# A change to a kernel

A Trainium2 kernel in raw Bass. Each change is traced through the code before it is run; then its result is given, and at the end why.

## The inputs

The reference program's inputs, by name, type and shape:

~~~text
x: float32 [4, 128, 64, 64]
L0_conv_Wq: float32 [128, 128]
L0_conv_bq: float32 [128]
L0_conv_Wk: float32 [128, 128]
L0_conv_bk: float32 [128]
L1_conv_w1: float32 [16, 128]
L1_conv_in_gamma: float32 [16]
L1_conv_in_beta: float32 [16]
L1_conv_w2: float32 [1152, 16]
L1_conv_b2: float32 [1152]
L2_conv_dw_w: float32 [128, 1, 7, 7]
L2_conv_dw_b: float32 [128]
L2_conv_ln_g: float32 [128]
L2_conv_ln_b: float32 [128]
L2_conv_w1: float32 [512, 128]
L2_conv_b1: float32 [512]
L2_conv_w2: float32 [128, 512]
L2_conv_b2: float32 [128]
L2_conv_ls: float32 [128]
L3_conv_offset_w: float32 [27, 128, 3, 3]
L3_conv_offset_b: float32 [27]
L3_conv_weight: float32 [128, 128, 3, 3]
L3_conv_bias: float32 [128]
L3_conv_gamma: float32 [128]
L3_conv_beta: float32 [128]
L3_conv_run_mean: float32 [128]
L3_conv_run_var: float32 [128]
~~~

## The kernel

This version passes the check below. Parts that the changes do not touch are left out, as marked.

~~~python
from contextlib import ExitStack
import concourse.bass as bass
from concourse import mybir
F32 = mybir.dt.float32
BF16 = mybir.dt.bfloat16
I32 = mybir.dt.int32
U32 = mybir.dt.uint32
ALU = mybir.AluOpType
ACT = mybir.ActivationFunctionType
AX = mybir.AxisListType
N, C, H, W = 4, 128, 64, 64
L = H * W
CH = 512
NCH = L // CH
ROWS = CH // W
T = L // 128
TB = CH // 128
PAD = 3
HP = H + 2 * PAD
K1 = 9
GROUP = C // 32
RED = C // 8
HID = 4 * C
FT = HID // 128
KT = 49
PE_TAPS = 24
DVE_TAPS = KT - PE_TAPS
NOFF = 27
TW = W + 2
TABLE = TW * TW
PATCH = 4 * C
# ... lines 32 to 37 left out
BQ, BK, DWB, LNG, LNB, B2, LS, BIAS, GAMMA, BETA, MEAN, VAR = range(12)
B1 = 12
L1B = B1 + FT
DWW = L1B + K1
NVEC = DWW + KT
ST_RING, PT_RING, Q_RING = 2, 4, 3
L1_PE = 4
def build(nc, x, wq, wk, l1w1, l1w2, l1gb, l2w1, l2w2, offw, offb, dcnw, vecs, out):
    ctx = ExitStack()
    with ctx:
        def sb(name, shape, dt=F32):
            return ctx.enter_context(nc.sbuf_tensor(name, shape, dt))
        def sem(name):
            return ctx.enter_context(nc.semaphore(name))
        attn_out = nc.dram_tensor("attn_out", [L, C], F32).ap()
        x3_store = nc.dram_tensor("x3_store", [C, L], F32).ap()
        table = nc.dram_tensor("patch_table", [TABLE, PATCH], F32).ap()
        wq_s, wk_s = sb("wq_s", [C, C]), sb("wk_s", [C, C])
        l1w1_s = sb("l1w1_s", [C, 128])
        l1w2_s = sb("l1w2_s", [128, K1, C], BF16)
# ... lines 58 to 64 stand in the diff
        dwl = sb("dwl", [C, KT])
        offb_s = sb("offb_s", [NOFF, 1])
        dcnw_s = sb("dcnw_s", [C, K1, C])
        vec = sb("vec", [C, NVEC])
        ident = sb("ident", [128, 128])
        identb = sb("identb", [128, 128], BF16)
        gavg = sb("gavg", [128, 128])
        cavg = sb("cavg", [128, 128])
        ones2 = sb("ones2", [128, 128], BF16)
        mhalf = sb("mhalf", [128, 1])
        eps = sb("eps", [128, 1])
        b1f = sb("b1f", [128, FT])
        lsb2 = sb("lsb2", [128, 1])
        bn = sb("bn", [128, 4])
        xcol = sb("xcol", [128, 4])
        icol = sb("icol", [128, 1], I32)
        x_cur = sb("x_cur", [C, L])
        xn = sb("xn", [C, HP, HP])
        regk = sb("regk", [C, L])
        regq = sb("regq", [C, L])
        xl = sb("xl", [C, HP, HP], BF16)
# ... lines 86 to 94 left out
        ob = sb("ob", [128, CH])
        osb = sb("osb", [128, 2, 2 * (C + 1)])
        xst = sb("xst", [C, 2, CH])
        G = sb("G", [128, 2, K1, PATCH])
        val = sb("val", [128, 2, K1, C])
        valt = sb("valt", [C, K1, CH])
# ... lines 101 to 103 left out
        idx = sb("idx", [128, T * K1], U32)
        ve4 = sb("ve4", [128, TB])
# ... lines 106 to 111 stand in the diff
        kl = regk[:].bitcast(BF16)[:, L:2 * L]
        xlf = xl[:].rearrange("p r w -> p (r w)").bitcast(F32)
# ... lines 114 to 121 stand in the diff
        WKN = T * K1
        om = regq[:, 0:T * NOFF].rearrange("p (t o) -> p t o", o=NOFF)
        wrk = [regq[:, T * NOFF + a * WKN:T * NOFF + (a + 1) * WKN].rearrange("p (t k) -> p t k", k=K1)
               for a in range(11)]
        t_sb = regq
        z_all = regq
        offw_s = regq[:, 0:K1 * NOFF].rearrange("p (k o) -> p k o", o=NOFF)
# ... lines 129 to 134 stand in the diff
        valb = val[:].rearrange("p a k c -> p (a k c)").bitcast(BF16)
        ptb = pt[:].rearrange("p a n -> p (a n)").bitcast(BF16)
        DIAG_VAL = 2 * K1 * C * 2 // 128
        def diag(k, part):
            q = 2 * k + part
# ... lines 140 to 142 left out
        psum = ctx.enter_context(nc.psum_tensor("bank", [128, 8, CH], F32))
        P = [psum[:, b, :] for b in range(8)]
        TAIL, TAIL_TR, TAIL_CV = (N - 1) * T, P[0:3], P[4:6]
        O, ST, MX, TR, AUX = P[0:2], P[2:4], P[4:6], P[6:8], P[7]
        def rows(c):
            return shifted(c, 0, 0)
        def shifted(c, dy, dx, image=None):
            image = xn if image is None else image
            if isinstance(c, int):
                r0 = PAD + ROWS * c + dy
                return image[:, r0:r0 + ROWS, PAD + dx:PAD + dx + W]
            return image[:, bass.ds(c * ROWS + (PAD + dy), ROWS), PAD + dx:PAD + dx + W]
# ... lines 155 to 157 left out
        def cols(t, c, w=CH):
            if isinstance(c, int):
                return t[:, c * w:(c + 1) * w]
            return t[:, bass.ds(c * w, w)]
# ... lines 162 to 174 left out
        def tile_at(step, offset):
            for j in range(T):
# ... lines 177 to 182 stand in the diff
            return ap.rearrange("p (r w) -> p r w", w=W)
        def wait_alone(eng, semaphore, value):
            if not isinstance(value, int):
                value = eng.to_reg(value)
# ... lines 187 to 193 stand in the diff
            "st_rdy exp_done pv_done xst_rdy xft_ps xs_done xres_in o_evac ob_done r_out r_in "
            "t_ps t_ev in_ve in_pow in_ready relu_rdy tl_rdy l1w l1p l1s l1a l1f "
            "diag_rdy dwp y_rdy ln_m ln_d ln_sq ln_v ln_ve ln_rs ln_dg ln_bc z_rdy hp gl mo me xa "
            "oc_ps oc_ev ot_ps ot_ev xs_rdy xt_ps xt_ev om_rdy em_rdy grid_rdy idx_rdy x3_out tbl_w "
            "gat0 gat1 gat2 gat3 val_rdy tr_ps tr_ev conv_ps res_rdy xr_in fin fin_out tail_ps").split()}
# ... lines 199 to 203 left out
        WEIGHTS = len(weights) + len(weights5)
        block = ctx.enter_context(nc.Block())
        @block.sync
        def _(sp):
            sp.sem_inc(s["fin_out"], 16)
            sp.dma_start(x_cur[:], x[0]).then_inc(s["x_in"], 16)
            for dst, src in weights:
                sp.dma_start(dst, src).then_inc(s["w_in"], 16)
            wait_alone(sp, s["pool_setup"], 1)
            for dst, src in weights5:
                sp.dma_start(dst, src).then_inc(s["w_in"], 16)
            tab = table.rearrange("(y x) e -> y x e", x=TW)
            edge = (0, TW - 2, TW - 1)
# ... lines 217 to 222 stand in the diff
                sp.dma_start(xres.rearrange("p (t c) -> p t c", c=C), src).then_inc(s["xres_in"], 16)
            def attention_store(n, i):
                sp.wait_ge(s["ob_done"], NCH * n + i + 1)
                dst = attn_out.rearrange("(i t p) c -> i p t c", t=TB, p=128)[i]
                sp.dma_start(dst, ob[:].rearrange("p (t c) -> p t c", c=C)).then_inc(s["r_out"], 16)
# ... lines 228 to 230 left out
            def dcn_load(g):
                sp.dma_start(xr[:], cols(x3_store, g)).then_inc(s["xr_in"], 16)
            def dcn_store(m, g):
                Gb = m * NCH + g
                sp.wait_ge(s["fin"], Gb + 1)
                dst = out[m] if isinstance(m, int) else out[bass.ds(m, 1)].rearrange("a c l -> (a c) l")
                sp.dma_start(cols(dst, g), fo[:]).then_inc(s["fin_out"], 16)
                if g + 1 < NCH:
                    dcn_load(g + 1)
            def sample(n, dcn, more):
                if dcn:
                    dcn_load(0)
                    wait_alone(sp, s["idx_rdy"], n)
                residual_rows(n, 0)
                for i in range(NCH):
                    if i + 1 < NCH:
                        sp.wait_ge(s["xs_done"], NCH * n + i + 1)
# ... lines 248 to 253 stand in the diff
                            wait_alone(sp, s["val_rdy"], T * n + 2)
                        wait_alone(sp, s["r_out"], 16 * (NCH * n + i))
                        attention_load(n, 0, C - C // NCH)
                    if dcn:
# ... lines 258 to 260 left out
                wait_alone(sp, s["r_out"], 16 * NCH * (n + 1))
                attention_load(n, C - C // NCH, C)
                wait_alone(sp, s["xa"], NCH * (n + 1) + 2)
                sp.wait_ge(s["fin"], NCH * n)
# ... lines 265 to 270 left out
                for half in range(2):
                    wait_alone(sp, s["xt_ev"], NCH * n + (half + 1) * NCH // 2 + 2)
                    for cy in range(2):
                        for cx in range(2):
                            for h in range(2):
                                y0 = h + 1 - cy
                                a0 = y0 // 2 + half * T // 2
                                dst = tb[y0 % 2, 1 - cx:1 - cx + W, a0:a0 + T // 2,
# ... lines 279 to 293 left out
            wait_alone(sp, s["tbl_w"], 256 * N)
            wait_alone(sp, s["fin_out"], 16 * NCH * N + 16)
        @block.tensor
        def _(pe):
            mm = nc.tensor.matmul
# ... lines 299 to 325 stand in the diff
            def value_transposes(n, c):
# ... lines 327 to 329 left out
                for t in range(TB):
                    last = nc.tensor.transpose(O[c % 2][:, t * 128:(t + 1) * 128],
                                               xst[:, c % 2, t * 128:(t + 1) * 128], ident[:])
                last.then_inc(s["vt_ps"], 1)
# ... lines 334 to 339 stand in the diff
                        pe.wait_ge(s["mx_red"], STEPS * n + at - 2)
                    mm(P[4 + at % 3], qh[:, t * 128:(t + 1) * 128], kh[:, mc * CH:(mc + 1) * CH],
                       start=True, stop=True).then_inc(s["mx_ps"], 1)
            def max_scores(n, at):
                i, st = at // T, at % T
# ... lines 345 to 348 left out
                mc = st % NCH
                mm(MX[at % 2], qh[:, q0:q0 + 128], kh[:, mc * CH:(mc + 1) * CH], start=True, stop=True)\
                    .then_inc(s["mx_ps"], 1)
            def shift_rows(n, i):
# ... lines 353 to 357 left out
                dst = AUX.bitcast(BF16)
# ... lines 359 to 415 left out
            def attention(n, dcn):
# ... lines 417 to 436 left out
                for at in range(STEPS):
# ... lines 438 to 446 left out
                    if r == Q_NEXT and i + 2 < NCH:
# ... lines 448 to 453 stand in the diff
                            if j is not None:
                                dcn_transposes(n - 1, j, part)
                            j = tile_at(at, 14 + part)
                            if j is not None:
                                dcn_conv(n - 1, j, part)
                weigh_values(n, STEPS - 1)
            def layer1(n):
                wait_alone(pe, s["gn_xn"], 4 * (4 * n + 2))
# ... lines 462 to 497 left out
            def layer2(n):
# ... lines 499 to 501 left out
                def step(c, u, conv=True, norm=True, result=True):
# ... lines 503 to 543 left out
                    if norm:
                        pe.wait_ge(s["z_rdy"], B + 2)
                        for f in range(FT):
                            pe.wait_ge(s["gl"], FT * (B - 1) + f + 1)
# ... lines 548 to 550 left out
                wait_alone(pe, s["xl_rdy"], 8 * n + 2)
                step(1, 1, result=False)
                wait_alone(pe, s["xl_rdy"], 8 * n + 4)
                with pe.Fori(1, NCH // 2) as j:
                    for u in range(2):
                        step(j * 2 + u, u)
# ... lines 557 to 600 stand in the diff
            def tail_transposes(j):
# ... lines 602 to 622 left out
        def _(act):
            A = nc.scalar.activation
            act.sem_inc(s["tr_ev"], 1)
            act.sem_inc(s["gl"], 2)
# ... lines 627 to 646 stand in the diff
            def shift_copy(n, i):
                act.wait_ge(s["sh_ps"], NCH * n + i + 1)
                A(m2[0:2, i % 2, :], AUX.bitcast(BF16)[0:2, 0:CH], ACT.Copy).then_inc(s["m_rdy"], 1)
            def input_copy(n, i):
# ... lines 651 to 655 left out
                A(as_rows(xst[:, 0, :]), rows(i), ACT.Copy).then_inc(s["xst_rdy"], 1)
# ... lines 657 to 680 left out
            def dcn_result(m, j):
# ... lines 682 to 684 left out
                A(fo[:, j % TB * 128:(j % TB + 1) * 128], TR[0][:, 384:512], ACT.Relu, bias=bn[:, 3:4],
                  scale=bn[:, 2:3]).then_inc(s["res_rdy"], 1)
            def attention(n, dcn):
# ... lines 688 to 692 left out
                for c in range(NCH):
                    act.wait_ge(s["k_ps"], NCH * n + c + 1)
# ... lines 695 to 705 stand in the diff
                    i, r = at // T, at % T
# ... lines 707 to 756 left out
            def layer2(n):
                wait_alone(act, s["l1f"], NCH * (n + 1) + 2)
                def step(c, u, norm=True, result=True):
# ... lines 760 to 766 left out
                    if norm:
                        act.wait_ge(s["ln_rs"], B)
                        act.wait_ge(s["z_rdy"], B)
                        for t in range(TB):
                            last = A(slots[:, L2DG + (1 - u), t * 128:(t + 1) * 128], ident[:], ACT.Copy,
                                     scale=rs4[:, t:t + 1])
# ... lines 773 to 778 left out
                    if norm:
                        act.wait_ge(s["mo"], B)
                        for f in range(FT):
                            act.wait_ge(s["hp"], FT * (B - 1) + f + 1)
# ... lines 783 to 785 left out
                with act.Fori(1, NCH // 2) as j:
                    for u in range(2):
                        step(j * 2 + u, u)
# ... lines 789 to 814 stand in the diff
                sample(n, True)
            def tail_corner(j):
                act.wait_ge(s["val_rdy"], TAIL + j + 1)
                act.wait_ge(gathered(j), landed(N - 1, j))
# ... lines 819 to 845 left out
        def _(dve):
# ... lines 847 to 850 left out
            dve.sem_inc(s["l1f"], 2)
            dve.sem_inc(s["y_rdy"], 2)
            dve.sem_inc(s["ln_d"], 1)
            dve.sem_inc(s["xa"], 2)
            dve.sem_inc(s["ot_ev"], 2)
            dve.sem_inc(s["xt_ev"], 2)
            v.memset(offb2[:], 0.0)
            v.memset(offwb[:], 0.0)
            v.memset(ones2[:], 0.0)
            v.memset(m2[:], 0.0)
            v.memset(cavg[:], 1.0 / C)
# ... lines 862 to 926 stand in the diff
                    dve.wait_ge(s["xh_rdy"], 4 * hi + h + 1)
                    v.tensor_tensor(xl[:, r, PAD:PAD + W], xn[:, r, PAD:PAD + W], xh[:, r, PAD:PAD + W],
                                    ALU.subtract).then_inc(s["xl_rdy"], 1)
            def q_low(n, i):
                dve.wait_ge(s["q_rdy"], NCH * n + i + 1)
                v.scalar_tensor_tensor(cols(ql, i % Q_RING), AUX, vec[:, BQ:BQ + 1], cols(qh, i % Q_RING),
                                       ALU.add, ALU.subtract).then_inc(s["ql_rdy"], 1)
# ... lines 934 to 941 left out
            def first_maximum(n, at):
                dve.wait_ge(s["mx_ps"], STEPS * n + at + 1)
                mc, t = at // TB, at % TB
                v.reduce_max(mxc[:, t, mc:mc + 1], P[4 + at % 3], AX.X).then_inc(s["mx_red"], 1)
            def max_reduce(n, at):
                dve.wait_ge(s["mx_ps"], STEPS * n + at + 1)
                t, mc = at % T // NCH, at % NCH
# ... lines 949 to 988 left out
            def attention(n, dcn):
# ... lines 990 to 999 left out
                for at in range(STEPS):
# ... lines 1001 to 1005 left out
                    if r == X_SUM:
# ... lines 1007 to 1012 stand in the diff
                            if j is not None:
                                interpolate(n - 1, j, part)
                        j = tile_at(at, 20)
                        if j is not None and j % TB == TB - 1:
# ... lines 1017 to 1063 left out
            def layer2(n):
                def step(c, u, conv=True, norm=True, result=True):
# ... lines 1066 to 1099 left out
                    if conv:
# ... lines 1101 to 1103 left out
                        v.tensor_tensor(cols(y_all, c), a, b, ALU.add).then_inc(s["y_rdy"], 1)
# ... lines 1105 to 1109 left out
                with dve.Fori(1, NCH // 2) as j:
                    for u in range(2):
                        step(j * 2 + u, u)
# ... lines 1113 to 1128 stand in the diff
                wait_alone(dve, s["grid_rdy"], n + 1)
                low = []
# ... lines 1131 to 1161 left out
                v.tensor_tensor(ly, ly, wrk[6], ALU.mult)
                dve.drain()
                for corner, (a, b) in enumerate(((hy, hx), (hy, lx), (ly, hx), (ly, lx))):
                    v.tensor_tensor(w4[:, :, corner * K1:(corner + 1) * K1], a, b, ALU.mult)
# ... lines 1166 to 1183 stand in the diff
                sample(n, True)
            indices(N - 1)
            def tail_interpolate(j):
                dve.wait_ge(s["c0_rdy"], TAIL + j + 1)
                for corner in range(1, 4):
                    if corner > 1:
                        dve.drain()
                    for k in range(K1):
                        src = patches(j, k)[:, corner * C:(corner + 1) * C]
                        dst = val[:, j % 2, k, :]
# ... lines 1194 to 1203 left out
        def _(pool):
# ... lines 1205 to 1212 left out
            g.memset(fold[:], 0.0)
            g.memset(slots[:, 0, :], 0.0)
            g.iota(icol[:], pattern=[[0, 1]], base=0, channel_multiplier=1)
# ... lines 1216 to 1223 stand in the diff
            g.affine_select(out=gv, in_=gv, compare_op=ALU.is_ge, fill=0.0, base=0,
                            pattern=[[-GROUP, C // GROUP], [0, GROUP]], channel_multiplier=1)
            pool.drain()
            g.affine_select(out=gv, in_=gv, compare_op=ALU.is_ge, fill=0.0, base=GROUP - 1,
# ... lines 1228 to 1239 stand in the diff
                    wait_alone(pool, s["k_rdy"], NCH * n + c + 1)
                    g.tensor_copy(kh[:, piece], xst[:, c % 2, :]).then_inc(s["kh_rdy"], 1)
                    pool.drain()
                    g.tensor_tensor(kl[:, piece], xst[:, c % 2, :], kh[:, piece], ALU.subtract)\
                        .then_inc(s["kl_rdy"], 1)
            def layer1(n):
                wait_alone(pool, s["in_ve"], n + 1)
                g.tensor_tensor(isc[:, 3:4], isc[:, 2:3], mhalf[:], ALU.pow).then_inc(s["in_pow"], 1)
                g.memset(xlf.bitcast(U32)[:, 0:2 * PATCH + CH], 0)
                g.memset(vtf.bitcast(U32)[:, 0:HP * HP // 2], 0).then_inc(s["xh_zero"], 1)
                for c in range(NCH):
                    p, part = prod[c % 3], pool_part[:, c % 2, :]
# ... lines 1252 to 1267 left out
            def layer3_prepare(n):
# ... lines 1269 to 1272 left out
                pool.sem_inc(s["grid_rdy"], 1)
            def gathers(m, j):
                for k in range(K1):
                    g.indirect_dma_start(
                        out=patches(j, k), out_offset=None, in_=table[:],
# ... lines 1278 to 1285 stand in the diff
                    for j in range(T):
                        if j == TB - 1:
                            wait_alone(pool, s["gn_xn"], 4 * (4 * n + 1))
# ... lines 1289 to 1299 stand in the diff
                sample(n, True)
            wait_alone(pool, s["idx_rdy"], N)
            wait_alone(pool, s["tbl_w"], 256 * N)
            wait_alone(pool, s["x3_out"], 16 * N)
# ... lines 1304 to 1306 left out
def kernel(**inputs):
# ... lines 1308 to 1311 left out
    col = lambda v: v.reshape(-1, C).T
# ... lines 1313 to 1340 left out
~~~

## The check

Each version is built for the chip and then run in the instruction-level simulator with its race detector on. The run must end, and the outputs must be finite and agree with the reference within bounds. A version can fail by a data race, a semaphore race, a deadlock, NaN or inf, wrong values, a read of memory that it has not written, or a refusal by the build. The simulator fills memory that was never written with NaN and refuses most reads of bytes that still belong to an earlier tile.

## Change 1, to the kernel above

~~~diff
--- before.py
+++ after.py
@@ -58,7 +58,7 @@
         l1gb_s = sb("l1gb_s", [128, 2])
         l2w1_s = sb("l2w1_s", [C, HID])
         l2w2_s = sb("l2w2_s", [C, FT, C])
-        offwb = sb("offwb", [C, K1, 128], BF16)
+        offwb = sb("offwb", [C, K1, 2, 32], BF16)
         fold = sb("fold", [128, NOFF])
         offb2 = sb("offb2", [128, 1])
         dwh = sb("dwh", [C, KT], BF16)
@@ -106,6 +106,7 @@
         rs4 = sb("rs4", [128, TB])
         bst = sb("bst", [128, NCH, 6])
         gst = sb("gst", [128, 8])
+        gx = sb("gx", [128, N, 8])
         ist = sb("ist", [128, NCH, 6])
         isc = sb("isc", [128, 6])
         kh = regk[:].bitcast(BF16)[:, 0:L]
@@ -114,8 +115,9 @@
         xres = xlf[:, 2 * PATCH:2 * PATCH + CH]
         tb = regk[:].bitcast(BF16)[:, 0:L]
         pool_part = regk[:, L // 2:L // 2 + 2 * CH].rearrange("p (u n) -> p u n", u=2)
-        w2st = regk[:, 0:K1 * C].rearrange("p (k c) -> p k c", c=C)
-        w2rest = regk[:, K1 * C:2 * K1 * C].rearrange("p (k c) -> p k c", c=C)
+        valtf = valt[:].rearrange("p k n -> p (k n)")
+        w2st = valtf[:, 0:K1 * C].rearrange("p (k c) -> p k c", c=C)
+        w2rest = valtf[:, K1 * C:2 * K1 * C].rearrange("p (k c) -> p k c", c=C)
         vtf = vt[:].rearrange("p t c -> p (t c)")
         xh = vtf.bitcast(BF16)[:, 0:HP * HP].rearrange("p (r w) -> p r w", w=HP)
         y_all = regk
@@ -129,6 +131,7 @@
         om54 = val[:].rearrange("p a k c -> p (a k c)")[:, 0:2 * CH].rearrange("p (u n) -> p u n", u=2)
         xt = valt[:].rearrange("p k n -> p (k n)")[:, 0:T * C]
         slots = G[:].rearrange("p a k n -> p (a k) n")
+        x_ahead = [G[:].rearrange("p a k n -> p (a k n)")[:, b * L:(b + 1) * L] for b in range(2)]
         prod = [G[:, 0], G[:, 1], valt]
         L2Y, L2SQ, L2DG, L2O = 0, 4, 6, 8
         hid = valt[:, 0:2 * FT, :].rearrange("p (u f) n -> p u f n", f=FT)
@@ -177,6 +180,12 @@
                 if begin(j) + offset == step:
                     return j
             return None
+        def ahead(q):
+            return 40 + 50 * (q - 1)
+        def norm_index(n, stage):
+            return N + 3 * n + stage - 1 if stage else n
+        def image_quarter(c):
+            return min(3, (ROWS * c + ROWS) // (H // 4))
         def not_first(n):
             return not (isinstance(n, int) and n == 0)
         def as_rows(ap):
@@ -187,7 +196,7 @@
                 eng.wait_ge(semaphore, 1)
             eng.wait_ge(semaphore, value)
         s = {name: sem(name) for name in (
-            "w_in pool_setup dve_setup pe_setup b2_rows b2_in bn_ve bn_pow zeroed "
+            "w_in pool_setup dve_early dve_setup pe_setup b2_rows b2_in xg_in bn_ve bn_pow zeroed "
             "x_in gn_stats gn_grp gn_dev gn_ve gn_pow gn_ready gn_xn "
             "k_ps k_rdy kh_rdy kl_rdy vt_ps vt_rdy c0_rdy ql_rdy xh_zero xh_rdy xl_rdy offw_rdy "
             "q_ps q_rdy mx_ps mx_red mh_rdy sh_ps m_rdy "
@@ -217,6 +226,8 @@
             for q, part in enumerate([tab[a] for a in edge] + [tab[:, a, :] for a in edge]):
                 sp.dma_start(part, slots[0:TW, 0, :]).then_inc(s["zeroed"], 16)
                 sp.wait_ge(s["zeroed"], 16 * (q + 1))
+            for q in range(1, 3):
+                sp.dma_start(x_ahead[(q - 1) % 2], x[q]).then_inc(s["xg_in"], 16)
             def residual_rows(n, i):
                 src = x[n] if isinstance(n, int) else x[bass.ds(n, 1)].rearrange("o c l -> (o c) l")
                 src = src.rearrange("(i t a) (q c) -> i (a q) t c", t=TB, a=TB, c=C)[i]
@@ -248,6 +259,9 @@
                         residual_rows(n, i + 1)
                     if i < TB:
                         attention_store(n, i)
+                    if not dcn and i == 1:
+                        sp.wait_ge(s["gn_stats"], norm_index(1, 0) + 1)
+                        sp.dma_start(x_ahead[0], x[3]).then_inc(s["xg_in"], 16)
                     if i == NCH - 1:
                         wait_alone(sp, s["gn_xn"], 4 * (4 * n + 1))
                         if dcn:
@@ -299,27 +313,36 @@
             pe.sem_inc(s["tr_ps"], 4)
             for name in ("mo", "xt_ps", "ot_ps"):
                 pe.sem_inc(s[name], 2)
-            pe.wait_ge(s["w_in"], 16 * WEIGHTS)
-            pe.wait_ge(s["pool_setup"], 1)
-            for f in range(FT):
-                last = mm(P[0][:, f:f + 1], l2w1_s[:, f * 128:(f + 1) * 128], vec[:, LNB:LNB + 1],
-                          start=True, stop=True)
-            last.then_inc(s["pe_setup"], 1)
-            nc.tensor.transpose(P[1][0:K1, 0:C], vec[:, L1B:L1B + K1], ident[:]).then_inc(s["pe_setup"], 1)
-            pe.wait_ge(s["dve_setup"], 1)
+            def group_norm_first(gi, bank, g):
+                pe.wait_ge(s["gn_stats"], gi + 1)
+                mm(bank[:, 0:1], gavg[:], g[:, 0:1], start=True, stop=True).then_inc(s["gn_grp"], 1)
+            def group_norm_second(gi, bank, g):
+                pe.wait_ge(s["gn_dev"], gi + 1)
+                mm(bank[:, 0:1], gavg[:], g[:, 3:4], start=True, stop=True).then_inc(s["gn_grp"], 1)
             def group_norm(gi):
-                pe.wait_ge(s["gn_stats"], gi + 1)
-                mm(O[0][:, 0:1], gavg[:], gst[:, 0:1], start=True, stop=True).then_inc(s["gn_grp"], 1)
-                pe.wait_ge(s["gn_dev"], gi + 1)
-                mm(O[1][:, 0:1], gavg[:], gst[:, 3:4], start=True, stop=True).then_inc(s["gn_grp"], 1)
+                group_norm_first(gi, O[0], gst)
+                group_norm_second(gi, O[1], gst)
+            def setup():
+                pe.wait_ge(s["w_in"], 16 * WEIGHTS)
+                for f in range(FT):
+                    last = mm(TR[0][:, f:f + 1], l2w1_s[:, f * 128:(f + 1) * 128], vec[:, LNB:LNB + 1],
+                              start=True, stop=True)
+                last.then_inc(s["pe_setup"], 1)
+                nc.tensor.transpose(TR[1][0:K1, 0:C], vec[:, L1B:L1B + K1], ident[:]).then_inc(s["pe_setup"], 1)
+                pe.wait_ge(s["dve_early"], 1)
+                pe.wait_ge(s["b2_rows"], 1)
             def q_project(n, i):
-                if i == 1:
+                if i == 0 and n:
+                    pe.wait_ge(s["xt_ev"], NCH * n + 2)
+                elif i == 1:
                     pe.wait_ge(s["ql_rdy"], NCH * n + 1)
                 elif i > 1:
                     pe.wait_ge(s["xs_done"], NCH * n + i - 1)
                 mm(AUX, wq_s[:], rows(i), start=True, stop=True).then_inc(s["q_ps"], 1)
             def key_chunk(n, c):
                 wait_alone(pe, s["gn_xn"], 16 * n + c // 2 + 1)
+                if c == 0 and n:
+                    pe.wait_ge(s["oc_ev"], NCH * n + 2)
                 if c >= 2:
                     pe.wait_ge(s["k_rdy"], NCH * n + c - 1)
                 mm(ST[c % 2], wk_s[:], rows(c), start=True, stop=True).then_inc(s["k_ps"], 1)
@@ -334,6 +357,10 @@
             def first_maxima(n, mc):
                 pe.wait_ge(s["kh_rdy"], NCH * n + mc + 1)
                 pe.wait_ge(s["q_rdy"], NCH * n + 1)
+                if mc == 0 and n:
+                    pe.wait_ge(s["ot_ev"], NCH * n + 2)
+                elif mc == 0:
+                    pe.wait_ge(s["dve_setup"], 1)
                 for t in range(TB):
                     at = TB * mc + t
                     if at >= 3:
@@ -448,6 +475,12 @@
                         q_project(n, i + 2)
                     if r == SHIFT and i + 1 < NCH:
                         shift_rows(n, i + 1)
+                    if not dcn:
+                        for q in range(1, N):
+                            if at == ahead(q) + 20:
+                                group_norm_first(norm_index(q, 0), TR[0], gx[:, q, :])
+                            if at == ahead(q) + 23:
+                                group_norm_second(norm_index(q, 0), TR[0], gx[:, q, :])
                     if dcn:
                         for part in range(3):
                             j = tile_at(at, 11 + part)
@@ -557,44 +590,48 @@
                 step(NCH, 0, conv=False)
                 step(NCH + 1, 1, conv=False, norm=False)
             def layer3_prepare(n):
-                def two_chunks(j):
-                    for u in range(2):
-                        c = j * 2 + u
-                        pe.wait_ge(s["oc_ev"], NCH * n + c + 1)
-                        for k in range(K1):
-                            dy, dx = k // 3 - 1, k % 3 - 1
-                            mm(as_rows(ST[u][:]), offwb[:, k, :], shifted(c, dy, dx, xh),
-                               start=(k == 0), stop=False)
-                            last = mm(as_rows(ST[u][:]), offwb[:, k, :], shifted(c, dy, dx, xl),
-                                      start=False, stop=(k == K1 - 1))
-                        last.then_inc(s["oc_ps"], 1)
-                    for u in range(2):
-                        c = j * 2 + u
-                        pe.wait_ge(s["xs_rdy"], NCH * n + c + 1)
-                        pe.wait_ge(s["xt_ev"], NCH * n + c + 1)
-                        for t in range(TB):
-                            last = nc.tensor.transpose(TR[u][:, t * 128:(t + 1) * 128],
-                                                       xst[:, u, t * 128:(t + 1) * 128], ident[:])
-                        last.then_inc(s["xt_ps"], 1)
-                        wait_alone(pe, s["oc_ev"], NCH * n + c + 1 + 2)
-                        wait_alone(pe, s["ot_ev"], NCH * n + c + 1)
-                        for t in range(TB):
-                            last = mm(MX[u][:, t * NOFF:(t + 1) * NOFF], om54[:, u, t * 128:(t + 1) * 128],
-                                      fold[:], start=True, stop=True)
-                        last.then_inc(s["ot_ps"], 1)
-                with pe.Fori(0, NCH // 2 - 1) as j:
-                    wait_alone(pe, s["xl_rdy"], 8 * n + 6 + j)
-                    two_chunks(j)
-                two_chunks(NCH // 2 - 1)
+                def offsets(c):
+                    pe.wait_ge(s["xl_rdy"], 8 * n + 4 + image_quarter(c) + 1)
+                    pe.wait_ge(s["oc_ev"], NCH * n + c + 1)
+                    for at in range(3 * K1):
+                        k, (part, image) = at // 3, ((0, xh), (0, xl), (1, xh))[at % 3]
+                        col = 32 * (at % 4)
+                        last = mm(as_rows(ST[c % 2][col:col + 32, :]), offwb[:, k, part, :],
+                                  shifted(c, k // 3 - 1, k % 3 - 1, image),
+                                  start=(at < 4), stop=(at >= 3 * K1 - 4), skip_group_check=True)
+                    last.then_inc(s["oc_ps"], 1)
+                def image_rows(c):
+                    pe.wait_ge(s["xs_rdy"], NCH * n + c + 1)
+                    pe.wait_ge(s["xt_ev"], NCH * n + c + 1)
+                    for t in range(TB):
+                        last = nc.tensor.transpose(TR[c % 2][:, t * 128:(t + 1) * 128],
+                                                   xst[:, c % 2, t * 128:(t + 1) * 128], ident[:])
+                    last.then_inc(s["xt_ps"], 1)
+                def offset_rows(c):
+                    pe.wait_ge(s["oc_ev"], NCH * n + c + 1 + 2)
+                    pe.wait_ge(s["ot_ev"], NCH * n + c + 1)
+                    for t in range(TB):
+                        last = mm(MX[c % 2][:, t * NOFF:(t + 1) * NOFF], om54[:, c % 2, t * 128:(t + 1) * 128],
+                                  fold[:], start=True, stop=True)
+                    last.then_inc(s["ot_ps"], 1)
+                for c in range(NCH):
+                    offsets(c)
+                    image_rows(c)
+                    if c:
+                        offset_rows(c - 1)
+                offset_rows(NCH - 1)
             def sample(n, dcn):
-                group_norm(4 * n)
+                if n == 0:
+                    group_norm(norm_index(0, 0))
+                    setup()
                 attention(n, dcn)
-                group_norm(4 * n + 1)
+                group_norm(norm_index(n, 1))
                 layer1(n)
-                group_norm(4 * n + 2)
+                group_norm(norm_index(n, 2))
                 layer2(n)
-                group_norm(4 * n + 3)
+                group_norm(norm_index(n, 3))
                 layer3_prepare(n)
+            pe.wait_ge(s["pool_setup"], 1)
             sample(0, False)
             for n in range(1, N):
                 sample(n, True)
@@ -627,20 +664,19 @@
             act.sem_inc(s["me"], 2)
             act.sem_inc(s["ln_ve"], 1)
             act.sem_inc(s["oc_ev"], 2)
-            act.wait_ge(s["w_in"], 16 * WEIGHTS)
-            act.wait_ge(s["pool_setup"], 1)
-            act.wait_ge(s["b2_rows"], 1)
-            for row in range(96, 99):
-                act.dma_start(w2st[row:row + 1], xst[0:K1, 0, 0:C]).then_inc(s["b2_in"], 16)
-            act.wait_ge(s["dve_setup"], 1)
-            def group_norm(gi, parts=False):
+            def group_norm(gi, g, parts=False):
                 act.wait_ge(s["gn_ready"], gi + 1)
                 for h in range(4):
                     r = H // 4
                     src = as_rows(x_cur[:, h * r * W:(h + 1) * r * W])
                     for image, done in ((xn, "gn_xn"), (xh, "xh_rdy")) if parts else ((xn, "gn_xn"),):
                         A(image[:, PAD + h * r:PAD + (h + 1) * r, PAD:PAD + W], src, ACT.Identity,
-                          bias=gst[:, 6:7], scale=gst[:, 5:6]).then_inc(s[done], 1)
+                          bias=g[:, 6:7], scale=g[:, 5:6]).then_inc(s[done], 1)
+            def bias_rows():
+                act.wait_ge(s["b2_rows"], 1)
+                for row in range(96, 99):
+                    act.dma_start(w2st[row:row + 1], ob[0:K1, 0:C]).then_inc(s["b2_in"], 16)
+                act.wait_ge(s["w_in"], 16 * WEIGHTS)
             def q_evacuate(n, i):
                 act.wait_ge(s["q_ps"], NCH * n + i + 1)
                 A(cols(qh, i % Q_RING), AUX, ACT.Identity, bias=vec[:, BQ:BQ + 1]).then_inc(s["q_rdy"], 1)
@@ -695,11 +731,15 @@
                     if c >= 2:
                         act.wait_ge(s["vt_ps"], NCH * n + c - 1)
                         act.wait_ge(s["kl_rdy"], NCH * n + c - 1)
+                    elif n:
+                        act.wait_ge(s["xt_ps"], NCH * n + 2)
                     A(xst[:, c % 2, :], ST[c % 2], ACT.Identity, bias=vec[:, BK:BK + 1])\
                         .then_inc(s["k_rdy"], 1)
                     if c:
                         values(c - 1)
                 values(NCH - 1)
+                if n == 0:
+                    act.wait_ge(s["dve_setup"], 1)
                 q_evacuate(n, 1)
                 shift_copy(n, 0)
                 for at in range(STEPS):
@@ -789,26 +829,36 @@
                 step(NCH, 0)
                 step(NCH + 1, 1, norm=False)
             def layer3_prepare(n):
-                wait_alone(act, s["gn_xn"], 4 * (4 * n + 4))
-                with act.Fori(0, NCH // 2) as j:
-                    for u in range(2):
-                        c = j * 2 + u
-                        act.wait_ge(s["xt_ps"], NCH * n + c + 1)
-                        A(as_rows(xst[:, u, :]), rows(c), ACT.Copy).then_inc(s["xs_rdy"], 1)
-                        act.wait_ge(s["oc_ps"], NCH * n + c + 1)
-                        act.wait_ge(s["ot_ps"], NCH * n + c + 1)
-                        A(om54[:, u, :], ST[u][:], ACT.Identity, bias=offb2[:]).then_inc(s["oc_ev"], 1)
+                def image_copy(c):
+                    act.wait_ge(s["xt_ps"], NCH * n + c + 1)
+                    act.wait_ge(s["gn_xn"], 16 * n + 12 + image_quarter(c) + 1)
+                    A(as_rows(xst[:, c % 2, :]), rows(c), ACT.Copy).then_inc(s["xs_rdy"], 1)
+                def offset_evacuate(c):
+                    act.wait_ge(s["oc_ps"], NCH * n + c + 1)
+                    act.wait_ge(s["ot_ps"], NCH * n + c + 1)
+                    A(om54[:, c % 2, :], ST[c % 2], ACT.Identity, bias=offb2[:]).then_inc(s["oc_ev"], 1)
+                image_copy(0)
+                for c in range(NCH):
+                    if c + 1 < NCH:
+                        image_copy(c + 1)
+                    offset_evacuate(c)
                 act.wait_ge(s["om_rdy"], n + 1)
                 A(wrk[6], om[:, :, 18:27], ACT.Exp, scale=-1.0).then_inc(s["em_rdy"], 1)
             def sample(n, dcn):
-                group_norm(4 * n)
+                if n:
+                    act.wait_ge(s["x_in"], 16 * (n + 1))
+                    act.wait_ge(s["xl_rdy"], 8 * n)
+                    group_norm(norm_index(n, 0), gx[:, n, :])
+                else:
+                    group_norm(0, gst)
+                    bias_rows()
                 attention(n, dcn)
-                group_norm(4 * n + 1)
+                group_norm(norm_index(n, 1), gst)
                 layer1(n)
                 act.wait_ge(s["xh_zero"], n + 1)
-                group_norm(4 * n + 2, parts=True)
+                group_norm(norm_index(n, 2), gst, parts=True)
                 layer2(n)
-                group_norm(4 * n + 3, parts=True)
+                group_norm(norm_index(n, 3), gst, parts=True)
                 layer3_prepare(n)
             sample(0, False)
             for n in range(1, N):
@@ -862,65 +912,92 @@
             v.memset(eps[:], 1e-5)
             dve.drain()
             v.memset(ones2[0:2, :], 1.0)
-            dve.wait_ge(s["w_in"], 16 * WEIGHTS)
             dve.wait_ge(s["pool_setup"], 1)
             v.memset(l1gb_s[96:99, 1:2], 1.0)
             v.tensor_copy(identb[:], ident[:])
-            dve.wait_ge(s["pe_setup"], 2)
-            v.tensor_copy(xst[0:K1, 0, 0:C], P[1][0:K1, 0:C]).then_inc(s["b2_rows"], 1)
             v.tensor_copy(xcol[:, 0:1], icol[:])
-            v.tensor_copy(offb2[0:NOFF, :], offb_s[:])
-            v.tensor_copy(offwb[:, :, 0:NOFF], offw_s)
-            v.tensor_copy(dwh[:], vec[:, DWW:DWW + KT])
             dve.drain()
-            v.tensor_tensor(offwb[:, :, NOFF:2 * NOFF], offw_s, offwb[:, :, 0:NOFF], ALU.subtract)
-            dve.wait_ge(s["b2_in"], 48)
-            v.tensor_copy(l1w2_s[:], w2st)
-            dve.drain()
-            v.tensor_tensor(w2rest, w2st, l1w2_s[:], ALU.subtract)
-            dve.drain()
-            v.tensor_copy(l1w2_s[:], w2rest)
-            dve.drain()
-            v.tensor_tensor(l1w2_s[64:128], w2rest[64:128], l1w2_s[64:128], ALU.subtract)
-            dve.drain()
-            v.tensor_copy(l1w2_s[96:98], w2rest[96:98])
-            dve.drain()
-            v.tensor_copy(l1w2_s[96:97], w2st[96:97])
-            v.tensor_copy(l1w2_s[0:RED], w2st[0:RED])
-            v.tensor_copy(l1w2_s[32:32 + RED], w2st[32:32 + RED])
-            v.tensor_tensor(dwl[:], vec[:, DWW:DWW + KT], dwh[:], ALU.subtract)
-            v.tensor_scalar(bn[:, 0:1], vec[:, VAR:VAR + 1], 1e-5, None, ALU.add).then_inc(s["bn_ve"], 1)
-            v.tensor_tensor(lsb2[:], vec[:, LS:LS + 1], vec[:, B2:B2 + 1], ALU.mult)
-            v.tensor_tensor(b1f[:], P[0][:, 0:FT], vec[:, B1:B1 + FT], ALU.add)
-            v.tensor_scalar(l2w1_s[:], l2w1_s[:], vec[:, LNG:LNG + 1], None, ALU.mult)
-            dve.wait_ge(s["bn_pow"], 1)
-            v.tensor_scalar(bn[:, 2:3], bn[:, 1:2], vec[:, GAMMA:GAMMA + 1], None, ALU.mult)
-            v.tensor_tensor(bn[:, 0:1], vec[:, BIAS:BIAS + 1], vec[:, MEAN:MEAN + 1], ALU.subtract)
             v.tensor_scalar(xcol[:, 1:2], xcol[:, 0:1], float(W), None, ALU.is_ge)
             dve.drain()
-            v.scalar_tensor_tensor(bn[:, 3:4], bn[:, 0:1], bn[:, 2:3], vec[:, BETA:BETA + 1], ALU.mult, ALU.add)
             v.scalar_tensor_tensor(xcol[:, 2:3], xcol[:, 1:2], -float(W), xcol[:, 0:1], ALU.mult, ALU.add)
             dve.drain()
-            dve.sem_inc(s["dve_setup"], 1)
-            def chunk_stats(c):
+            dve.sem_inc(s["dve_early"], 1)
+            def setup():
+                dve.wait_ge(s["pe_setup"], 2)
+                v.tensor_copy(ob[0:K1, 0:C], TR[1][0:K1, 0:C]).then_inc(s["b2_rows"], 1)
+                v.tensor_scalar(bn[:, 0:1], vec[:, VAR:VAR + 1], 1e-5, None, ALU.add).then_inc(s["bn_ve"], 1)
+                v.tensor_copy(offb2[0:NOFF, :], offb_s[:])
+                v.tensor_copy(offwb[:, :, 0, 0:NOFF], offw_s)
+                v.tensor_copy(dwh[:], vec[:, DWW:DWW + KT])
+                dve.drain()
+                v.tensor_tensor(offwb[:, :, 1, 0:NOFF], offw_s, offwb[:, :, 0, 0:NOFF], ALU.subtract)
+                v.tensor_tensor(dwl[:], vec[:, DWW:DWW + KT], dwh[:], ALU.subtract)
+                v.tensor_tensor(lsb2[:], vec[:, LS:LS + 1], vec[:, B2:B2 + 1], ALU.mult)
+                v.tensor_tensor(b1f[:], TR[0][:, 0:FT], vec[:, B1:B1 + FT], ALU.add)
+                v.tensor_scalar(l2w1_s[:], l2w1_s[:], vec[:, LNG:LNG + 1], None, ALU.mult)
+                dve.wait_ge(s["bn_pow"], 1)
+                v.tensor_scalar(bn[:, 2:3], bn[:, 1:2], vec[:, GAMMA:GAMMA + 1], None, ALU.mult)
+                v.tensor_tensor(bn[:, 0:1], vec[:, BIAS:BIAS + 1], vec[:, MEAN:MEAN + 1], ALU.subtract)
+                dve.drain()
+                v.scalar_tensor_tensor(bn[:, 3:4], bn[:, 0:1], bn[:, 2:3], vec[:, BETA:BETA + 1],
+                                       ALU.mult, ALU.add)
+                dve.wait_ge(s["b2_in"], 48)
+                v.tensor_copy(l1w2_s[:], w2st)
+                dve.drain()
+                v.tensor_tensor(w2rest, w2st, l1w2_s[:], ALU.subtract)
+                dve.drain()
+                v.tensor_copy(l1w2_s[:], w2rest)
+                dve.drain()
+                v.tensor_tensor(l1w2_s[64:128], w2rest[64:128], l1w2_s[64:128], ALU.subtract)
+                dve.drain()
+                v.tensor_copy(l1w2_s[96:98], w2rest[96:98])
+                dve.drain()
+                v.tensor_copy(l1w2_s[96:97], w2st[96:97])
+                v.tensor_copy(l1w2_s[0:RED], w2st[0:RED])
+                v.tensor_copy(l1w2_s[32:32 + RED], w2st[32:32 + RED])
+                dve.drain()
+                dve.sem_inc(s["dve_setup"], 1)
+            def chunk_stats(c, image=None):
+                image = x_cur if image is None else image
                 dst = bst[:, c, :] if isinstance(c, int) else bst[:, bass.ds(c, 1), :].rearrange("p a s -> p (a s)")
-                v.bn_stats(dst, cols(x_cur, c))
+                v.bn_stats(dst, cols(image, c))
+            def norm_collect(g):
+                dve.drain()
+                v.bn_aggr(g[:, 0:2], bst[:].rearrange("p c s -> p (c s)"))
+                dve.drain()
+                dve.sem_inc(s["gn_stats"], 1)
+            def norm_mean(gi, g, bank):
+                dve.wait_ge(s["gn_grp"], 2 * gi + 1)
+                v.tensor_tensor(g[:, 2:3], g[:, 0:1], bank[:, 0:1], ALU.subtract)
+                v.tensor_copy(g[:, 7:8], bank[:, 0:1])
+                dve.drain()
+                v.scalar_tensor_tensor(g[:, 3:4], g[:, 2:3], g[:, 2:3], g[:, 1:2], ALU.mult, ALU.add)\
+                    .then_inc(s["gn_dev"], 1)
+            def norm_variance(gi, g, bank):
+                dve.wait_ge(s["gn_grp"], 2 * gi + 2)
+                v.tensor_scalar(g[:, 4:5], bank[:, 0:1], 1e-5, None, ALU.add).then_inc(s["gn_ve"], 1)
+            def norm_finish(gi, g):
+                dve.wait_ge(s["gn_pow"], gi + 1)
+                v.tensor_scalar(g[:, 6:7], g[:, 7:8], g[:, 5:6], -1.0, ALU.mult, ALU.mult)\
+                    .then_inc(s["gn_ready"], 1)
             def group_norm(gi):
-                dve.drain()
-                v.bn_aggr(gst[:, 0:2], bst[:].rearrange("p c s -> p (c s)"))
-                dve.drain()
-                dve.sem_inc(s["gn_stats"], 1)
-                dve.wait_ge(s["gn_grp"], 2 * gi + 1)
-                v.tensor_tensor(gst[:, 2:3], gst[:, 0:1], O[0][:, 0:1], ALU.subtract)
-                v.tensor_copy(gst[:, 7:8], O[0][:, 0:1])
-                dve.drain()
-                v.scalar_tensor_tensor(gst[:, 3:4], gst[:, 2:3], gst[:, 2:3], gst[:, 1:2], ALU.mult, ALU.add)\
-                    .then_inc(s["gn_dev"], 1)
-                dve.wait_ge(s["gn_grp"], 2 * gi + 2)
-                v.tensor_scalar(gst[:, 4:5], O[1][:, 0:1], 1e-5, None, ALU.add).then_inc(s["gn_ve"], 1)
-                dve.wait_ge(s["gn_pow"], gi + 1)
-                v.tensor_scalar(gst[:, 6:7], gst[:, 7:8], gst[:, 5:6], -1.0, ALU.mult, ALU.mult)\
-                    .then_inc(s["gn_ready"], 1)
+                norm_collect(gst)
+                norm_mean(gi, gst, O[0])
+                norm_variance(gi, gst, O[1])
+                norm_finish(gi, gst)
+            def norm_ahead(q, r):
+                if r % 2 == 0 and 0 <= r < 2 * NCH:
+                    if r == 0:
+                        dve.wait_ge(s["xg_in"], 16 * q if q < 3 else 48)
+                    chunk_stats(r // 2, x_ahead[(q - 1) % 2])
+                if r == 18:
+                    norm_collect(gx[:, q, :])
+                if r == 21:
+                    norm_mean(norm_index(q, 0), gx[:, q, :], TR[0])
+                if r == 24:
+                    norm_variance(norm_index(q, 0), gx[:, q, :], TR[0])
+                if r == 26:
+                    norm_finish(norm_index(q, 0), gx[:, q, :])
             def low_part(hi, quarters):
                 for h in quarters:
                     r = slice(PAD + h * (H // 4), PAD + (h + 1) * (H // 4))
@@ -1007,6 +1084,9 @@
                         input_sum(n, i)
                     if r == Q_NEXT + 1 and i + 2 < NCH:
                         q_low(n, i + 2)
+                    if not dcn:
+                        for q in range(1, N):
+                            norm_ahead(q, at - ahead(q))
                     if dcn:
                         for part in range(SPT):
                             j = tile_at(at, 3 + part)
@@ -1113,16 +1193,22 @@
                 step(NCH, 0, conv=False)
                 step(NCH + 1, 1, conv=False, norm=False)
             def layer3_prepare(n):
-                low_part(2 * n + 1, range(4))
-                with dve.Fori(0, NCH // 2) as j:
-                    for u in range(2):
-                        c = j * 2 + u
-                        dve.wait_ge(s["xt_ps"], NCH * n + c + 1 + 2)
-                        if not_first(n):
-                            dve.wait_ge(s["conv_ps"], T * n)
-                        v.tensor_copy(cols(xt, c), TR[u][:]).then_inc(s["xt_ev"], 1)
-                        dve.wait_ge(s["ot_ps"], NCH * n + c + 1 + 2)
-                        v.tensor_copy(cols(regq, c, TB * NOFF), MX[u][:, 0:TB * NOFF]).then_inc(s["ot_ev"], 1)
+                def image_evacuate(c):
+                    dve.wait_ge(s["xt_ps"], NCH * n + c + 1 + 2)
+                    if n and c == 0:
+                        dve.wait_ge(s["conv_ps"], T * n)
+                    v.tensor_copy(cols(xt, c), TR[c % 2]).then_inc(s["xt_ev"], 1)
+                def offset_evacuate(c):
+                    dve.wait_ge(s["ot_ps"], NCH * n + c + 1 + 2)
+                    v.tensor_copy(cols(regq, c, TB * NOFF), MX[c % 2][:, 0:TB * NOFF]).then_inc(s["ot_ev"], 1)
+                low_part(2 * n + 1, (0, 1))
+                for c in range(NCH):
+                    image_evacuate(c)
+                    if c:
+                        offset_evacuate(c - 1)
+                    if c < 2:
+                        low_part(2 * n + 1, (c + 2,))
+                offset_evacuate(NCH - 1)
                 dve.drain()
                 dve.sem_inc(s["om_rdy"], 1)
             def indices(n):
@@ -1166,18 +1252,20 @@
                 dve.drain()
                 dve.sem_inc(s["idx_rdy"], 1)
             def sample(n, dcn):
-                wait_alone(dve, s["x_in"], 16 * (n + 1))
-                for c in range(NCH):
-                    chunk_stats(c)
-                group_norm(4 * n)
+                if n == 0:
+                    dve.wait_ge(s["x_in"], 16)
+                    for c in range(NCH):
+                        chunk_stats(c)
+                    group_norm(norm_index(0, 0))
+                    setup()
                 if dcn:
                     indices(n - 1)
                 attention(n, dcn)
-                group_norm(4 * n + 1)
+                group_norm(norm_index(n, 1))
                 layer1(n)
-                group_norm(4 * n + 2)
+                group_norm(norm_index(n, 2))
                 layer2(n)
-                group_norm(4 * n + 3)
+                group_norm(norm_index(n, 3))
                 layer3_prepare(n)
             sample(0, False)
             for n in range(1, N):
@@ -1216,8 +1304,8 @@
             pool.drain()
             g.affine_select(out=ident[:], in_=ident[:], compare_op=ALU.not_equal, fill=1.0, base=0,
                             pattern=[[-1, 128]], channel_multiplier=1)
-            for half in range(2):
-                g.affine_select(out=fold[:], in_=fold[:], compare_op=ALU.not_equal, fill=1.0, base=-half * NOFF,
+            for quarter in range(4):
+                g.affine_select(out=fold[:], in_=fold[:], compare_op=ALU.not_equal, fill=1.0, base=-quarter * 32,
                                 pattern=[[-1, NOFF]], channel_multiplier=1)
                 pool.drain()
             gv = gavg[:].rearrange("p (g e) -> p g e", e=GROUP)
@@ -1228,12 +1316,9 @@
                             pattern=[[GROUP, C // GROUP], [0, GROUP]], channel_multiplier=-1)
             pool.drain()
             pool.sem_inc(s["pool_setup"], 1)
-            pool.wait_ge(s["bn_ve"], 1)
-            g.tensor_tensor(bn[:, 1:2], bn[:, 0:1], mhalf[:], ALU.pow).then_inc(s["bn_pow"], 1)
-            pool.wait_ge(s["dve_setup"], 1)
-            def group_norm(gi):
+            def group_norm(gi, st):
                 wait_alone(pool, s["gn_ve"], gi + 1)
-                g.tensor_tensor(gst[:, 5:6], gst[:, 4:5], mhalf[:], ALU.pow).then_inc(s["gn_pow"], 1)
+                g.tensor_tensor(st[:, 5:6], st[:, 4:5], mhalf[:], ALU.pow).then_inc(s["gn_pow"], 1)
             def keys(n):
                 for c in range(NCH):
                     piece = slice(c * CH, (c + 1) * CH)
@@ -1278,8 +1363,14 @@
                         in_offset=bass.IndirectOffsetOnAxis(ap=idx[:, j * K1 + k:j * K1 + k + 1], axis=0))\
                         .then_inc(gathered(j), 16)
             def sample(n, dcn):
-                group_norm(4 * n)
+                if n == 0:
+                    group_norm(norm_index(0, 0), gst)
+                    pool.wait_ge(s["bn_ve"], 1)
+                    g.tensor_tensor(bn[:, 1:2], bn[:, 0:1], mhalf[:], ALU.pow).then_inc(s["bn_pow"], 1)
                 keys(n)
+                if not dcn:
+                    for q in range(1, N):
+                        group_norm(norm_index(q, 0), gx[:, q, :])
                 if dcn:
                     wait_alone(pool, s["idx_rdy"], n)
                     wait_alone(pool, s["tbl_w"], 256 * n)
@@ -1289,11 +1380,11 @@
                         if j >= TB:
                             wait_alone(pool, s["val_rdy"], (n - 1) * T + j - TB + 1 + 2)
                         gathers(n - 1, j)
-                group_norm(4 * n + 1)
+                group_norm(norm_index(n, 1), gst)
                 layer1(n)
-                group_norm(4 * n + 2)
+                group_norm(norm_index(n, 2), gst)
                 layer2(n)
-                group_norm(4 * n + 3)
+                group_norm(norm_index(n, 3), gst)
                 layer3_prepare(n)
             sample(0, False)
             for n in range(1, N):
~~~

### Trace

1. The hunks in order.
- `offwb` becomes [C, K1, 2, 32] bf16; `gx` [128, N, 8] is new.
- `w2st`/`w2rest` move from `regk` to `valt`; `x_ahead` is two L-wide views of `G`.
- Helpers `ahead`, `norm_index`, `image_quarter`; semaphores `dve_early`, `xg_in`.
- SP loads x[1], x[2] into `x_ahead`, and x[3] at i == 1 of sample 0.
- PE: setup moves to TR[0]/TR[1]; the group norms are split; new waits on `xt_ev`, `oc_ev`, `ot_ev`; norms ahead go in TR[0]; `layer3_prepare` is unrolled, with four column tiles in ST.
- ACT: `bias_rows`, `group_norm(gi, g)`, unrolled `layer3_prepare`.
- DVE: setup split, norm-ahead, unrolled `layer3_prepare`, `sample` without stats for n > 0.
- Pool: `fold` in quarters, norm indices, `bn_pow` moved.

2. Norm numbering. `norm_index(n,0)` = n and `norm_index(n,s)` = N+3n+s-1. Execution order on PE, DVE and Pool: 0 (sample 0 start), 1, 2, 3 (ahead, in attention 0), then 4, 5, 6 (sample 0), 7, 8, 9 (sample 1), and so on to 15. Each wait uses gi+1, or 2gi+1 and 2gi+2 on `gn_grp`, so the counts climb without a hole. `gn_xn` counts ACT's order, which is still four images per sample, so 16n+12+quarter+1 names the third-stage image. The numbering agrees.

3. ahead(q) = 40, 90, 140. DVE runs stats at r = 0, 2, ..., 14, collects at 18, means at 21, variance at 24, finish at 26. PE issues at 20 and 23. STEPS is NCH*T = 256 by `i, st = at // T, at % T`, so the last, 166, fits. Windows do not overlap, and `bst` is reused safely because `norm_collect` drains both before and after its `bn_aggr`. Could PE at step 60 wait on DVE step 58 while DVE waits on PE for a later step? DVE's step-61 `norm_mean` needs PE step 60; PE at 60 needs DVE at 58. PE generally runs ahead in `max_scores`, at most by a few steps: DVE at step 58 needs only PE products of about 58 and earlier. No cycle shows. Pool's group norms follow `keys(0)`, with `layer1` after. No Pool work during attention 0 is shown that would be held, apart from the three norms.

4. TR[0] in attention 0: is bank 6 free then? TR is P[6:8], and first maxima use `P[4 + at % 3]`, that is banks 4, 5 and 6. Those end before the step loop; `max_scores` uses MX, banks 4 and 5. TR[0] in attention otherwise serves `dcn_transposes` and `dcn_conv`, only if dcn. AUX is P[7] = TR[1]. The norm's second product at PE step 63 overwrites column 0 after `gn_dev`, which DVE increments after the mean reads; the `v.tensor_copy` into column 7 precedes the drain. Bank 6 holds.

5. First maxima for n = 0 wait on `dve_setup` at mc == 0, since DVE's `setup` reads TR[0] (bank 6) for `b1f`. The printed ACT line waits for `dve_setup` after `values(NCH - 1)`, before `q_evacuate(n, 1)`. DVE setup needs `b2_in` 48 from ACT `bias_rows`, which precedes attention; `bn_pow` from Pool, after Pool's `group_norm(0)` and before `keys`. Pool's `bn_ve` comes early in DVE `setup`. PE `setup` waits `b2_rows`, given by DVE after `pe_setup` 2. No cycle. PE's q projection writes AUX = bank 7 = TR[1] after `b2_rows`, so the transposed rows have been read.

6. Who reads `valt` and `ob` early? `ob` is written by DVE in setup and read by ACT's DMA; later writes to `ob` come in attention after DVE has waited `b2_in` 48. `w2st` rows 96 to 98 come from ACT's DMA, rows 0 to 79 from the weight load. Is the weight list's `w2st` load guarded? It is in left-out lines. The former code waited `w_in` and then issued the three DMAs; now `bias_rows` issues the DMAs after `b2_rows`. `b2_rows` follows PE's `w_in` wait at WEIGHTS through `pe_setup`, so all loads have landed, and a row overlap is ordered. `valt` and `w2rest`: 2*9*128 = 2304 of 9*512 = 4608. `valt` serves as `prod[2]` only in layer1, which follows DVE setup.

7. `offw_s` lies in `regq[:, 0:243]`, which overlaps what attention puts into `regq`? `z_all` and `t_sb` are used later; in attention `qh`/`ql` are declared in left-out lines. If they lived in `regq`, `q_evacuate(0, 0)` by ACT could precede DVE's read of `offw_s`. ACT waits `dve_setup` only before `q_evacuate(n, 1)`. The position of `q_evacuate(n, 0)` and the declarations of `qh`/`ql` are not printed. The design places the wait where the author needed it; nothing printed decides it. `offwb` is then read in layer 3, long after.

8. G at the start: SP writes `x_ahead[0]` over G floats 0..4095 while `slots[0:TW, 0, :]` is the zero source. The loop's `wait_ge(zeroed, 16 * (q + 1))` ends each DMA, so all reads precede the loads. Pool's memset of `slots[:, 0, :]` precedes `pool_setup`, which SP waits on. G per partition is 2*9*512 = 9216 floats, and 2*4096 = 8192 fits. Do other users touch G in attention 0? `prod` is layer1, `slots` layer2; `gathers` need dcn. DVE reads `x_ahead` by step 154, before layer1. Pool's layer1 writes `prod[0]` after `group_norm(4)`, after DVE's attention. x[3] goes to `x_ahead[0]` for q = 3: (3-1)%2 = 0, after `gn_stats >= norm_index(1,0)+1` = 2, which is after the q = 1 stats.

9. `xg_in`: q = 1 waits 16 while x[1] and x[2] are both in flight on the same semaphore. SP issues both DMAs back to back with no wait between. The Trainium skill says under the DMA page that two DMAs in flight sharing one semaphore can let a wait pass before the first has landed, since each engine posts its own increment. Does anything order them? After `sp.wait_ge(s["zeroed"], 96)` the loop runs q = 1, 2 with no wait. DVE's `dve.wait_ge(s["xg_in"], 16 * q if q < 3 else 48)` at q = 1 waits 16, which partial increments of both transfers could meet if nothing earlier covers the loads. Before step 40 no other printed wait covers `xg_in`.

10. Could the checker treat it as ordered? The passing code uses `w_in` in bulk with one total wait, and `zeroed` with a wait per DMA. `fin_out` has `sp.wait_ge(s["fin"], Gb + 1)` between DMAs. `b2_in` is a total wait of 48. `x_in` has one per sample. `residual_rows` issues i + 1 after `xs_done`, which implies the former was consumed. `r_out` stores wait for `ob_done`; that producer presumably waits on the earlier store. So every printed partial wait has its earlier DMA closed; for this one no printed line shows it. If nothing earlier shows the waiter that they landed, the 16 can be met by either DMA, which is the definition of a semaphore race.

11. Layer 3 tiles. `offwb[:, k, part, :]` is 128 rows by 32 columns, output `ST[c % 2][col:col + 32]` at 0, 32, 64, 96: legal column tiles. Starts at < 4 clear each quadrant separately, as the Trainium skill's PSUM page has zero regions per quadrant. Last four of 27 carry stop. `fold` is 1 at p = 32q + o, and `offwb` columns 27 to 31 are zeroed by `memset(offwb)`. The third product xh × low part completes the sum. `offb2` is added only to rows 0 to 26, once. Values agree.

12. Layer 3 order: `image_rows(c)` needs `xt_ev` c+1 (preset 2), so c = 2 needs DVE's evacuation of 0; DVE's `low_part` for quarter 2 comes after it, and `offsets(0)` needs quarter `image_quarter(0)` = min(3, 16//16) = 1, given by the first two. c = 1 needs quarter 1, c = 2 quarter 1 (24//16), c = 3 quarter 2, given after `image_evacuate(0)`. No hang.

13. Weighing: numbering, banks, tiles and setup order hold on the printed lines. The one fault suspected is the wait for 16 on `xg_in`, with two loads issued and no printed line that orders them before it. The forecast is a semaphore race at DVE's step 40 wait, with the data race on `x_ahead[0]` as its consequence.

Verdict before the run: it fails with a semaphore race (chance of passing: 14 in 100).

### Result

The version passed the check. It also gave the right result on a Trainium2 chip.

## Why change 1 passed

A near version failed with a data race:

~~~text
RaceCondition: Single-core race (core 0)
READ(xn) without proper synchronization with prior op WRITE(xn) which is Activation instruction #500, but this READ is only synchronized with Activation instructions through #499.
Prior Instruction I-23476 : ACT Activation wait:S[gn_ready]>=7 out=[dt.float32@xn_set+213:[[4900, 128], [70, 16], [1, 64]]] in=[dt.float32@x_cur_set:[[4096, 128], [1, 1024]], dt.float32@gst_set+6:[[8, 128], [1, 1]], dt.float32@gst_set+5:[[8, 128], [1, 1]], 0] func=ActivationFunctionType.Identity  update:S[gn_xn]++1
[cut]
~~~

From that version to this one:

~~~diff
--- before.py
+++ after.py
@@ -832,4 +832,5 @@
                 def image_copy(c):
                     act.wait_ge(s["xt_ps"], NCH * n + c + 1)
+                    act.wait_ge(s["gn_xn"], 16 * n + 12 + image_quarter(c) + 1)
                     A(as_rows(xst[:, c % 2, :]), rows(c), ACT.Copy).then_inc(s["xs_rdy"], 1)
                 def offset_evacuate(c):
~~~

The removed ACT line `wait_alone(act, s["gn_xn"], 4 * (4 * n + 4))` was what ordered the copies out of `xn` behind the third norm of the layers. Its replacement is `act.wait_ge(s["gn_xn"], 16 * n + 12 + image_quarter(c) + 1)`.

At n = 0 the images of norms 0, 4 and 5 give 12 increments, and norm 6 gives 13 to 16. With ROWS = 8, `image_quarter` is 0, 1, 1, 2, 2, 3, 3, 3. `image_copy(0)` therefore waits for 13, the first quarter. `rows(c)` lies in quarter c // 2, never above `image_quarter(c)`.

The near version lacks this line. Its message names the write with `gn_ready` at 7 (norm 6) at `xn` offset 213 = 3 * 70 + 3, the first quarter. The unnamed reader is an `image_copy`, since the one line that differs adds a wait only there. `rows(0)` and `rows(1)` both lie in that quarter, and the only other waits of these two copies, `xt_ps` at 1 and 2, are met by the preset 2. The rule, from the message and the repair, is that ACT issue order does not order a read behind ACT's own write.

On `xg_in`, the run shows only that the checker accepted a wait of 16 with two SP loads issued on that semaphore. The DMA skill page calls such counts unsafe while both DMAs are in flight. About 40 attention steps pass before that wait, so both loads have likely landed.

The trace in hindsight. Steps 9 and 10 decided the forecast. Step 10 calls a 16 that can be met by either DMA, if nothing earlier shows the waiter that they landed, "the definition of a semaphore race". It assumed that the partial increments described on the DMA skill page could meet this wait early; the pass speaks against that for these two SP loads. The code does hold the pattern, and the passing version still has it: `16 * q` at q = 1, with x[1] and x[2] both issued on `xg_in`. The checker's rule is not printed, so the step should have stated a hazard and a lower certainty.

Step 12 says "min(3, 16//16) = 1" for c = 0. ROWS is 512 // 64 = 8, so it is 8 // 16 = 0; its no-hang finding stands.

No step asked what the removed `wait_alone(act, s["gn_xn"], ...)` protected. Step 2 checked the new count only as numbering. The preset `xt_ps` of 2 shows that `image_copy(0)` and `image_copy(1)` have no other guard.

To carry over. When a loop with one wait ahead of it is unrolled, find for each read the wait that now covers it, including reads of data the same ScalarE queue wrote, and discount waits already met by preset counts. A partial wait with two DMAs in flight on one semaphore is a chip hazard by the DMA skill page; ask first whether both are still in flight at the wait.
